# A change to a kernel

A Trainium2 kernel in Tile for eight cores. Each change is traced through the code before it is run; then its result is given, and at the end why.

## The inputs

From the reference program:

~~~python
kernel_name = 'mk_flamingo_gated_d2_seqx_r8_4fc3f5'
~~~

The reference program's inputs, by name, type and shape, before any split over the cores:

~~~text
x: bfloat16 [16, 128, 128]
ctx_1024: bfloat16 [16, 120, 128]
g_xattn: bfloat16 [2]
g_ffn: bfloat16 [2]
L0_xattn_Wq: bfloat16 [128, 128]
L0_xattn_bq: bfloat16 [128]
L0_xattn_Wk: bfloat16 [128, 128]
L0_xattn_bk: bfloat16 [128]
L0_xattn_Wv: bfloat16 [128, 128]
L0_xattn_bv: bfloat16 [128]
L0_xattn_Wo: bfloat16 [128, 128]
L0_xattn_bo: bfloat16 [128]
L0_ffn_norm_scale: bfloat16 [128]
L0_ffn_wg: bfloat16 [128, 16]
L0_ffn_bg: bfloat16 [16]
L0_ffn_w1: bfloat16 [16, 128, 256]
L0_ffn_b1: bfloat16 [16, 256]
L0_ffn_w2: bfloat16 [16, 128, 128]
L0_ffn_b2: bfloat16 [16, 128]
L1_xattn_Wq: bfloat16 [128, 128]
L1_xattn_bq: bfloat16 [128]
L1_xattn_Wk: bfloat16 [128, 128]
L1_xattn_bk: bfloat16 [128]
L1_xattn_Wv: bfloat16 [128, 128]
L1_xattn_bv: bfloat16 [128]
L1_ffn_W_exp: bfloat16 [128, 512]
L1_ffn_b_exp: bfloat16 [512]
L1_ffn_up_weights: bfloat16 [9, 256, 2, 2]
L1_ffn_up_bias: bfloat16 [512]
L1_ffn_down_weights: bfloat16 [9, 256, 2, 2]
L1_ffn_W_con: bfloat16 [512, 128]
L1_ffn_b_con: bfloat16 [128]
L1_ffn_down_bias: bfloat16 [128]
~~~

## The kernel

This version passes the check below.

~~~python
import math
import numpy as np
import ml_dtypes
import concourse.bass as bass
from concourse import mybir
ACTF = mybir.ActivationFunctionType
ALU = mybir.AluOpType
AX = mybir.AxisListType
F32 = mybir.dt.float32
BF16 = mybir.dt.bfloat16
CORES = ("core_a", "core_b", "hbm")
S, M, D, E = 128, 120, 128, 16
EPS = 1e-5
BIG = 3.0e38
def input_shard_spec():
    return {"x": (CORES, None, None), "ctx_1024": (CORES, None, None)}
C_ID = 0
C_MASK = 128
C_EROW = 132
C_N = 136
def _consts():
    c = np.zeros((128, C_N), np.float32)
    p = np.arange(128)
    c[p, C_ID + p] = 1
    for i in range(4):
        c[:, C_MASK + i] = (p % 32) // 8 == i
        c[:, C_EROW + i] = p % 32 == i
    return c.astype(ml_dtypes.bfloat16)
def _sel():
    z = np.zeros((128, 18, 128), np.float32)
    p = np.arange(128)
    for k in range(7):
        lo = 2 ** k
        n, c = p // (2 * lo), p // lo % 2
        if k < 4:
            z[n[c == 0], 2 * k, p[c == 0]] = 1
            z[n[c == 1], 2 * k + 1, p[c == 1]] = 1
        else:
            z[c * 2 ** (6 - k) + n, 4 + k, p] = 1
        z[2 * (p % lo) + c, 11 + k, p] = 1
    return z.reshape(128, 18 * 128).astype(ml_dtypes.bfloat16)
def kernel(tc, ins, outs):
    nc = tc.nc
    out = outs[0]
    cst = nc.inline_tensor(_consts(), name="ctab")
    csel = nc.inline_tensor(_sel(), name="ctab2")
    kclamp = 1.702 * 7.0 / (1.0 + math.exp(-1.702 * 7.0))
    with (
        tc.manual_schedule(),
        tc.tile_pool(name="w", bufs=1) as w,
        tc.tile_pool(name="a", bufs=1) as a,
        tc.tile_pool(name="ps", bufs=1, space=bass.MemoryType.PSUM) as ps,
    ):
        def prep(shape=(128, 512), dt=F32, tag="prep"):
            return ps.tile(list(shape), dt, name=tag, bufs=2 if tag in ("big0", "big1") else 1)
        def small(b, shape=(128, 512), dt=F32):
            return ps.tile(list(shape), dt, name=f"small{b}", bufs=1)
        def big(b, shape=(128, 512)):
            return ps.tile(list(shape), F32, name=f"big{b}", bufs=2)
        def sb(b, shape, dt, name, bufs=1):
            return a.tile(list(shape), dt, name=f"{name}_{b}", bufs=bufs)
        def tile(name, shape, dt=BF16):
            return w.tile(list(shape), dt, name=name)
        def load(t, src, eng=nc.sync):
            eng.dma_start(out=t, in_=src)
        row = lambda n: ins[n].rearrange("(r d) -> r d", d=128)
        colv = lambda n: ins[n].rearrange("(r p) -> p r", p=128)
        x_in = tile("x_in", [128, 2, 128])
        ct = tile("ct", [128, C_N])
        wk, wq, wv, wo = [tile(n, [128, 128]) for n in ("wk", "wq", "wv", "wo")]
        ctx = tile("ctx", [128, 2, 128])
        cols = tile("cols", [128, 14])
        brow = tile("brow", [1, 3, 128])
        gat = tile("gat", [128, 4])
        wg = tile("wg", [128, 16])
        bg = tile("bg", [128, 16])
        w1 = tile("w1", [128, E, 256])
        w2 = tile("w2", [128, E, 128])
        b2 = tile("b2", [16, 128])
        zs = tile("zs", [128, 18, 128])
        ut = tile("ut", [64, 16 * 127])
        dt_ = tile("dt_", [128, 1016])
        uv = tile("uv", [128, 2, 2, 4])
        dv = tile("dv", [128, 2, 2, 4])
        wexp = tile("wexp", [128, 512])
        wcon = tile("wcon", [128, 4, 128])
        wq1, wk1, wv1 = [tile(n, [128, 128]) for n in ("wq1", "wk1", "wv1")]
        brow2 = tile("brow2", [2, 128])
        upw = ins["L1_ffn_up_weights"].rearrange("k q a b -> k (q a b)")
        dnw = ins["L1_ffn_down_weights"].rearrange("k q a b -> k (q a b)")
        uoff = [16 * (2 ** k - 1) for k in range(7)]
        doff = [sum(2 ** (9 - q) for q in range(k)) for k in range(7)]
        w1d = ins["L0_ffn_w1"].rearrange("e h d -> h e d")
        ones = tile("ones", [128, 128])
        nc.vector.memset(ones[:], 1.0)
        hot = tile("hot", [128, 512])
        nc.gpsimd.memset(hot[:], 1.0)
        def heat(n, cols=512, tag="spare"):
            heater = prep((128, 512), F32, tag)
            for _ in range(n):
                nc.tensor.matmul(heater[:, 0:cols], hot[:, 0:128], hot[:, 0:cols], start=True, stop=True)
        load(x_in[:], ins["x"].rearrange("b s d -> s b d"))
        load(ct[:], cst[:, :])
        load(wk[:], ins["L0_xattn_Wk"][:, :])
        load(ctx[:M], ins["ctx_1024"].rearrange("b s d -> s b d"))
        load(wq[:], ins["L0_xattn_Wq"][:, :])
        load(cols[:, 1:2], colv("L0_xattn_bk"))
        load(cols[:, 0:1], colv("L0_xattn_bq"))
        load(wv[:], ins["L0_xattn_Wv"][:, :])
        load(wo[:], ins["L0_xattn_Wo"][:, :])
        load(wk1[:], ins["L1_xattn_Wk"][:, :])
        load(wq1[:], ins["L1_xattn_Wq"][:, :])
        load(cols[:, 4:5], colv("L1_xattn_bk"))
        load(cols[:, 3:4], colv("L1_xattn_bq"))
        load(gat[:, 0:2], ins["g_xattn"].rearrange("(a e) -> a e", a=1).broadcast_to([128, 2]))
        load(gat[:, 2:4], ins["g_ffn"].rearrange("(a e) -> a e", a=1).broadcast_to([128, 2]))
        load(cols[:, 13:14], colv("L0_xattn_bv"))
        load(brow[:, 1], row("L0_xattn_bo"))
        load(wv1[:], ins["L1_xattn_Wv"][:, :])
        load(brow[:, 2], row("L1_xattn_bv"))
        for t in range(2):
            load(uv[:, t], upw[7 + t].rearrange("(n o f) -> o n f", n=2, f=4))
        for t in range(2):
            load(dv[:, t], dnw[7 + t].rearrange("(n o f) -> o n f", n=2, f=4))
        zsd = csel[:, :].rearrange("p (z q) -> p z q", q=128)
        def up_load(k, eng):
            f = 4 * 2 ** k
            nn = 2 ** (6 - k)
            for c in range(2 if k >= 4 else 1):
                load(ut[c * nn:c * nn + nn, uoff[k]:uoff[k] + 4 * f].rearrange("n (j f) -> n j f", j=4)[:, :, 0:f - c],
                     upw[k].rearrange("(j n f) -> n j f", j=4, f=f)[:, :, c:f], eng)
        load(cols[:, 2:3], colv("L0_ffn_norm_scale"))
        b1z = tile("b1z", [128, 256])
        nc.vector.memset(b1z[:], 0.0)
        for c in range(2):
            load(b1z[64 * c:64 * c + 16], ins["L0_ffn_b1"][:, :])
        load(wg[:], ins["L0_ffn_wg"][:, :])
        load(bg[:], ins["L0_ffn_bg"].rearrange("(a e) -> a e", a=1).broadcast_to([128, 16]))
        load(w1[:, 0:4], w1d[:, 0:4])
        load(wexp[:], ins["L1_ffn_W_exp"][:, :])
        load(w1[:, 4:10], w1d[:, 4:10])
        load(zs[0:64, 0:11], zsd[0:64, 0:11])
        for k in (0, 1, 4, 5):
            up_load(k, nc.sync)
        load(w1[:, 10:16], w1d[:, 10:16])
        load(b2[:], ins["L0_ffn_b2"][:, :])
        load(w2[:], ins["L0_ffn_w2"].rearrange("e h d -> h e d"))
        def down_load(k, eng):
            r = 2 ** k
            nn = 2 ** (8 - k)
            load(dt_[0:2 * r, doff[k]:doff[k] + 2 * nn].rearrange("r (n f) -> r n f", n=nn),
                 dnw[k].rearrange("(n r f) -> r n f", n=nn, f=2), eng)
        load(zs[:, 11:18], zsd[:, 11:18])
        for k in range(7):
            down_load(k, nc.sync)
        def late_loads():
            load(cols[:, 9:13], colv("L1_ffn_b_exp"))
            load(wcon[:], ins["L1_ffn_W_con"].rearrange("(j o) d -> o j d", j=4))
            load(cols[:, 5:9], colv("L1_ffn_up_bias"))
            load(brow2[0:1], row("L1_ffn_b_con"))
            load(brow2[1:2], row("L1_ffn_down_bias"))
        mhalf = tile("mhalf", [128, 2], F32)
        nc.vector.memset(mhalf[:], -0.5)
        epsv = tile("epsv", [128, 2], F32)
        nc.vector.memset(epsv[:, 0:1], EPS)
        nc.vector.memset(epsv[:, 1:2], EPS * EPS / (1.0 + EPS))
        onef = tile("onef", [128, 1], F32)
        nc.vector.memset(onef[:], 1.0)
        warm = tile("warm", [128, 4], F32)
        nc.scalar.activation(warm[:, 0:1], mhalf[:, 0:1], ACTF.Exp)
        negm = [[tile(f"negm{b}{h}", [128, 4, 32]) for h in range(2)] for b in range(2)]
        lpad = [tile(f"lpad{b}", [128, 20], F32) for b in range(2)]
        vaug = [tile(f"vaug{b}", [128, E, 9]) for b in range(2)]
        for b in range(2):
            for h in range(2):
                nc.gpsimd.memset(negm[b][h][:], 0.0)
            nc.gpsimd.memset(vaug[b][:], 1.0)
            nc.gpsimd.memset(lpad[b][:], BIG)
        for k in (6, 3):
            up_load(k, nc.gpsimd)
        def transpose(outp, in_, k=128):
            nc.tensor.transpose(outp, in_, ct[:k, C_ID:C_ID + k])
        def ln_stats(b, xt, tag, n=1):
            st = sb(b, [128, 6], F32, "st" + tag)
            mv = sb(b, [128, 2], F32, "mv" + tag)
            v = sb(b, [128, n], F32, "v" + tag)
            nc.vector.bn_stats(st[:], xt)
            nc.vector.bn_aggr(mv[:], st[:])
            nc.vector.tensor_tensor(v[:], mv[:, 1:2].broadcast_to([128, n]), epsv[:, 0:n], ALU.add)
            return mv, v
        def rpow(b, v, tag, n=1):
            r = sb(b, [128, n], F32, "r" + tag)
            nc.gpsimd.tensor_tensor(r[:], v[:], mhalf[:, 0:n], ALU.pow)
            return r
        def center(b, xt, mv, r, tag):
            xn = sb(b, [128, 128], BF16, "xn" + tag)
            nc.vector.tensor_scalar(xn[:], xt, mv[:, 0:1], r, op0=ALU.subtract, op1=ALU.mult)
            return xn
        def tsmall(b, t):
            p = small(b, (128, 128), BF16)
            transpose(p[:], t[:])
            return p
        x1, base, x2, x3 = [None] * 2, [None] * 2, [None] * 2, [None] * 2
        wT = tile("wT", [128, 4, 128])
        vec = tile("vec", [128, 4], F32)
        ctxT = tile("ctxT", [128, 2, M])
        kbd = [tile(f"kbd{b}", [128, 4, M]) for b in range(2)]
        tg = tile("tg", [128, 4], F32)
        mask = ct[:, C_MASK:C_MASK + 4].unsqueeze(2).broadcast_to([128, 4, M])
        mv, v, r1, xn1, xnT, qT = [None] * 2, [None] * 2, [None] * 2, [None] * 2, [None] * 2, [None] * 2
        for b in range(2):
            mv[b], v[b] = ln_stats(b, x_in[:, b], "1")
            r1[b] = rpow(b, v[b], "1")
        heat(6, 512)
        pw = prep((128, 128), BF16)
        transpose(pw[:], wk[:])
        nc.vector.tensor_copy(wT[:, 0], pw[:])
        for b in range(2):
            xn1[b] = center(b, x_in[:, b], mv[b], r1[b][:], "1")
        pc = prep((128, 2, 128), BF16, "big1")
        for b in range(2):
            nc.tensor.transpose(pc[:, b, 0:M], ctx[:M, b], ct[:M, C_ID:C_ID + M])
        nc.scalar.copy(ctxT[:], pc[:, :, 0:M])
        p = tsmall(0, xn1[0])
        xnT[0] = sb(0, [128, 128], BF16, "xnT")
        nc.scalar.copy(xnT[0][:], p[:])
        pw = prep((128, 128), BF16)
        transpose(pw[:], wq[:])
        nc.scalar.copy(wT[:, 1], pw[:])
        pk = prep((128, 2, M), F32, "big1")
        nc.tensor.matmul(pk[:], wT[:, 0], ctxT[:], start=True, stop=True)
        p = tsmall(1, xn1[1])
        xnT[1] = sb(1, [128, 128], BF16, "xnT")
        nc.scalar.copy(xnT[1][:], p[:])
        nc.vector.tensor_copy(vec[:, 0:2], cols[:, 0:2])
        nc.vector.tensor_scalar(vec[:, 3:4], cols[:, 0:1], 8.0 ** -0.5, None, op0=ALU.mult)
        nc.vector.scalar_tensor_tensor(kbd[0][:], pk[:, 0].unsqueeze(1).broadcast_to([128, 4, M]), vec[:, 1:2], mask,
                                       op0=ALU.add, op1=ALU.mult)
        kT1 = tile("kT1", [128, M])
        def query_mm(b):
            pq = small(b, (128, 128))
            nc.tensor.matmul(pq[:], wT[:, 1], xnT[b][:], start=True, stop=True)
            return pq
        def query(b, pq):
            qT[b] = sb(b, [128, 128], BF16, "qT")
            if b == 0:
                nc.scalar.activation(qT[b][:], pq[:], ACTF.Identity, bias=vec[:, 3:4], scale=8.0 ** -0.5)
            else:
                nc.vector.tensor_scalar(qT[b][:], pq[:], vec[:, 0:1], 8.0 ** -0.5, op0=ALU.add, op1=ALU.mult)
        def keys1():
            nc.scalar.activation(kT1[:], pk[:, 1], ACTF.Identity, bias=vec[:, 1:2])
            up_load(2, nc.gpsimd)
            nc.gpsimd.tensor_tensor(kbd[1][:], kT1[:].unsqueeze(1).broadcast_to([128, 4, M]), mask, ALU.mult)
        def max_mm(b, j, tag):
            rr = slice(32 * j, 32 * j + 32)
            s1 = prep((128, 4, M), F32, tag)
            nc.tensor.matmul(s1[:].rearrange("p i k -> p (i k)"), qT[b][rr], kbd[b][rr].rearrange("p i k -> p (i k)"),
                             start=True, stop=True)
            return s1
        def max_red(b, j, s1):
            nc.vector.tensor_reduce(negm[b][j // 2][:, j, 0:4], s1[:], axis=AX.X, op=ALU.max, negate=True)
        nT, pT = [None] * 2, [None] * 2
        def max_t(b, h):
            pn = small(0, (128, 128), BF16)
            transpose(pn[:], negm[b][h][:].rearrange("p j c -> p (j c)"))
            return pn
        def max_c(b, h, pn, eng):
            if h == 0:
                nT[b] = sb(b, [128, 128], BF16, "nT")
                pT[b] = sb(b, [128, 4, 4, 128], BF16, "pT")
            rr = slice(64 * h, 64 * h + 64)
            (nc.scalar.copy if eng else nc.vector.tensor_copy)(nT[b][rr], pn[rr])
        def heat_in(t, n, cols=512):
            for _ in range(n):
                nc.tensor.matmul(t[:, 0:cols], hot[:, 0:128], hot[:, 0:cols], start=True, stop=True)
        def prob_t(tags, n):
            s2 = [prep((128, 512), F32, t) for t in tags]
            heat_in(s2[0], n)
            return s2
        def prob_mm(b, js, s2):
            for i in range(4):
                for j, s in zip(js, s2):
                    rr = slice(32 * j, 32 * j + 32)
                    o = s[:M, i * 128:i * 128 + 128]
                    nc.tensor.matmul(o, kbd[b][rr, i], qT[b][rr], start=True, stop=False)
                    nc.tensor.matmul(o, ct[rr, C_EROW + i:C_EROW + i + 1].broadcast_to([32, M]), nT[b][rr],
                                     start=False, stop=True)
        def prob_exp(b, j, s):
            nc.scalar.activation(pT[b][:M, j].rearrange("p i q -> p (i q)"), s[:M], ACTF.Exp)
        po = [None] * 2
        def pv_mm(b, hs):
            if hs[0] == 0:
                po[b] = prep((128, E, 9), F32, ("prep", "spare")[b])
            for h in hs:
                nc.tensor.matmul(po[b][:, h], pT[b][:M, h // 4, h % 4], vaug[b][:M, h], start=True, stop=True)
        obs = [None] * 2
        def attn_o(b):
            rec = sb(b, [128, E], F32, "rec")
            nc.vector.reciprocal(rec[:], po[b][:, :, 8])
            ob = obs[b] = sb(b, [128, E, 8], BF16, "ob")
            nc.vector.tensor_tensor(ob[:], po[b][:, :, 0:8], rec[:].unsqueeze(2).broadcast_to([128, E, 8]), ALU.mult)
        def attn_w1(b):
            pot = small(b, (128, 128), BF16)
            transpose(pot[:], obs[b][:].rearrange("p h d -> p (h d)"))
            return pot
        def attn_b(b, px):
            nc.tensor.matmul(px[:, 0:128], cols[:, 13:14].broadcast_to([128, 128]), wT[:, 3], start=True, stop=False)
            nc.tensor.matmul(px[:, 0:128], ones[0:1, 0:128], brow[:, 1], start=False, stop=False)
        def attn_w2(b, pot, px):
            oT = sb(b, [128, 128], BF16, "oT")
            nc.vector.tensor_copy(oT[:], pot[:])
            nc.tensor.matmul(px[:, 0:128], oT[:], wT[:, 3], start=False, stop=True)
        def attn_x(b, px):
            x1[b] = tile(f"x1_{b}", [128, 128], F32)
            nc.vector.scalar_tensor_tensor(x1[b][:], px[:, 0:128], tg[:, 0:1], x_in[:, b], op0=ALU.mult, op1=ALU.add)
        ident4 = ct[:, C_ID:C_ID + 128].unsqueeze(1).broadcast_to([128, 4, 128])
        cu = tile("cu", [128, 2, 2, 2, 2])
        cd = tile("cd", [128, 2, 2, 2, 2])
        dgu = tile("dgu", [128, 4, 4, 128])
        dgd = tile("dgd", [128, 4, 4, 128])
        def diag_u(j, eng):
            eng.tensor_tensor(dgu[:, j], ident4,
                              cu[:, j // 2, j % 2].rearrange("p a b -> p (a b)").unsqueeze(2).broadcast_to([128, 4, 128]),
                              ALU.mult)
        def diag_d(i, eng):
            eng.tensor_tensor(dgd[:, i], ident4,
                              cd[:, i // 2, i % 2].rearrange("p a b -> p (a b)").unsqueeze(2).broadcast_to([128, 4, 128]),
                              ALU.mult)
        def coef_up():
            for j1 in range(2):
                for j0 in range(2):
                    nc.gpsimd.tensor_tensor(
                        cu[:, j1, j0],
                        uv[:, 1].rearrange("p i0 (i1 c) -> p c i1 i0", c=2)[:, j1],
                        uv[:, 0].rearrange("p n (i0 c) -> p n c i0", c=2)[:, j1, j0].unsqueeze(1).broadcast_to([128, 2, 2]),
                        ALU.mult)
        fu = [None, None]
        fuo = [8 * (2 ** k - 1) for k in range(7)]
        fus = tile("fus", [128, 1016])
        def sel_up(ks):
            if ks[0] == 0:
                fu[0], fu[1] = bank((128, 504)), bank()
            for k in ks:
                nn, lo = 2 ** (6 - k), 2 ** k
                dst = fu[1][:, 0:512] if k == 6 else fu[0][:, fuo[k]:fuo[k] + 8 * lo]
                if k >= 4:
                    src = ut[0:2 * nn, uoff[k]:uoff[k] + 16 * lo].rearrange("n (j r w c) -> n c j w r", j=4, w=2, c=2)
                    nc.tensor.matmul(dst.rearrange("p (j w r) -> p j w r", j=4, w=2), zs[0:2 * nn, 4 + k], src[:, 0],
                                     start=True, stop=True)
                    continue
                src = ut[0:nn, uoff[k]:uoff[k] + 16 * lo].rearrange("n (j r w c) -> n c j w r", j=4, w=2, c=2)
                for c in range(2):
                    nc.tensor.matmul(dst.rearrange("p (j w r) -> p j w r", j=4, w=2), zs[0:nn, 2 * k + c], src[:, c],
                                     start=(c == 0), stop=(c == 1))
        xn2T = [tile(f"xn2T{b}", [128, 128]) for b in range(2)]
        gT = [tile(f"gT{b}", [16, 128]) for b in range(2)]
        gbc = [tile(f"gbc{b}", [128, E, 128]) for b in range(2)]
        mv2, r2 = [None] * 2, [None] * 2
        b2s = tile("b2s", [16, 128])
        def moe_const():
            nc.vector.tensor_scalar(vec[:, 2:3], cols[:, 2:3], (1.0 + EPS) ** -0.5, None, op0=ALU.mult)
            nc.vector.tensor_scalar(tgs[:], tg[:, 2:3], gscale, None, op0=ALU.mult)
            b1o = b1z[64:80, 1:256:2]
            nc.vector.tensor_scalar(b1o, b1o, 1.0, None, op0=ALU.add)
        v2s = [None] * 2
        def ln2_ops(b):
            st = sb(b, [128, 6], F32, "st2")
            mv2[b] = sb(b, [128, 2], F32, "mv2")
            v2 = v2s[b] = sb(b, [128, 2], F32, "v2")
            r2[b] = sb(b, [128, 2], F32, "r2")
            nc.vector.bn_stats(st[:], x1[b][:])
            yield
            nc.vector.bn_aggr(mv2[b][:], st[:])
            yield
            nc.vector.tensor_tensor(v2[:], mv2[b][:, 1:2].broadcast_to([128, 2]), epsv[:], ALU.add)
            nc.gpsimd.tensor_tensor(r2[b][:, 1:2], v2[:, 1:2], mhalf[:, 0:1], ALU.pow)
        def ln2_a(b):
            for _ in ln2_ops(b):
                pass
            return v2s[b]
        def ln2_p(b, v2):
            nc.gpsimd.tensor_tensor(r2[b][:, 0:1], v2[:, 0:1], mhalf[:, 0:1], ALU.pow)
        def ln2_b(b):
            xn = center(b, x1[b][:], mv2[b], r2[b][:, 1:2], "2")
            return tsmall(b, xn)
        def ln2_c(b, p, eng):
            if eng:
                nc.scalar.activation(xn2T[b][:], p[:], ACTF.Copy, scale=vec[:, 2:3])
            else:
                nc.vector.tensor_scalar(xn2T[b][:], p[:], vec[:, 2:3], None, op0=ALU.mult)
        nmx, sel, th = [None] * 2, [None] * 2, [None] * 2
        def router_l(b):
            pl = small(b, (128, 16))
            nc.tensor.matmul(pl[:], xn2T[b][:], wg[:], start=True, stop=True)
            return pl
        mx = [None] * 2
        def router_a(b, pl):
            lp = lpad[b]
            nc.vector.tensor_tensor(lp[:, 0:16], pl[:], bg[:], ALU.add)
            yield
            mx[b] = sb(b, [128, 8], F32, "mx")
            nc.vector.max(mx[b][:], lp[:])
            yield
            nmx[b] = sb(b, [128, 1], F32, "nmx")
            nc.vector.tensor_scalar(nmx[b][:], mx[b][:, 4:5], -0.5, None, op0=ALU.mult)
        def router_s(b):
            lp = lpad[b]
            rep = sb(b, [128, 20], F32, "rep")
            nc.vector.match_replace(rep[:], mx[b][:], lp[:], -BIG)
            sel[b] = sb(b, [128, 16], F32, "sel")
            nc.vector.tensor_tensor(sel[b][:], rep[:, 0:16], lp[:, 0:16], ALU.not_equal)
        def router_t(b):
            th[b] = sb(b, [128, 16], F32, "th")
            nc.scalar.activation(th[b][:], lpad[b][:, 0:16], ACTF.Tanh, bias=nmx[b][:], scale=0.5)
        def router_c(b, pg):
            nc.vector.tensor_copy(gT[b][:], pg[:])
            e0, n = 8 * b, 16 - 8 * b
            gscr = nc.dram_tensor(f"gscr{b}", [n, 128], BF16)
            nc.sync.dma_start(out=gscr[:, :], in_=gT[b][e0:16])
            if b == 0:
                late_loads()
            nc.sync.dma_start(out=gbc[b][:, e0:16],
                              in_=gscr[:, :].rearrange("(a e) t -> a e t", a=1).broadcast_to([128, n, 128]))
        def gate_bc(b, q):
            gp = bank((128, 4, 128))
            for ei in range(4):
                e = 4 * q + ei
                nc.tensor.matmul(gp[:, ei], gbs[b][:, e:e + 1].broadcast_to([128, 128]), ct[:, C_ID:C_ID + 128],
                                 start=True, stop=True)
            return gp
        def gate_cp(b, q, gp):
            nc.scalar.copy(gbc[b][:, 4 * q:4 * q + 4], gp[:])
        def ffn_base(b):
            ln2_p(b, v2s[b])
            k = sb(b, [128, 3], F32, "bk")
            nc.gpsimd.tensor_tensor(k[:, 0:1], r2[b][:, 0:1], tg[:, 2:3], ALU.mult)
            nc.gpsimd.tensor_tensor(k[:, 1:2], k[:, 0:1], onef[:], ALU.add)
            nc.gpsimd.tensor_tensor(k[:, 2:3], k[:, 0:1], mv2[b][:, 0:1], ALU.mult)
            base[b] = tile(f"base{b}", [128, 128], F32)
            nc.gpsimd.tensor_scalar(base[b][:], x1[b][:], k[:, 1:2], k[:, 2:3], op0=ALU.mult, op1=ALU.subtract)
        py, vs = [None] * 2, [[None] * 4 for _ in range(2)]
        hs, sas, ubs = {}, {}, {}
        cycle = ["big1", "big1", "spare", "prep", "big0", "big0"]
        turn = [0]
        def bank(shape=(128, 512), dt=F32):
            turn[0] += 1
            return prep(shape, dt, cycle[(turn[0] - 1) % 6])
        def h_bias(b, q):
            hs[b, q] = [bank(), bank()]
            for c, h in enumerate(hs[b, q]):
                o = C_ID + 64 * c + 4 * q
                nc.tensor.matmul(h[:], b1z[64 * c:64 * c + 64, c:256:2],
                                 ct[64 * c:64 * c + 64, o:o + 4].unsqueeze(2).broadcast_to([64, 4, 128]),
                                 start=True, stop=False)
        def h_mm(b, q, c):
            for ei in range(4):
                nc.tensor.matmul(hs[b, q][c][:, ei * 128:ei * 128 + 128], w1[:, 4 * q + ei, c:256:2], xn2T[b][:],
                                 start=False, stop=(ei == 3))
        def h_all(b, q):
            h_bias(b, q)
            for c in range(2):
                h_mm(b, q, c)
        lscale = kclamp / 8.0
        gscale = 1.0 / (1.702 * lscale)
        tgs = tile("tgs", [128, 1], F32)
        def silu(b, q):
            sas[b, q] = sb(b, [128, 2, 512], BF16, "sa", 4)
            nc.scalar.activation(sas[b, q][:, 0], hs[b, q][0][:], ACTF.Silu, scale=1.702)
        def lin(b, q):
            nc.scalar.activation(sas[b, q][:, 1], hs[b, q][1][:], ACTF.Copy, scale=lscale)
        def glu_ops(b, q):
            cl = sb(b, [128, 2, 512], BF16, "cl", 2)
            nc.vector.tensor_scalar(cl[:], sas[b, q][:], -6.0 * lscale, kclamp, op0=ALU.max, op1=ALU.min)
            yield
            yield
            vs[b][q] = sb(b, [128, 512], BF16, "v", 4)
            nc.vector.tensor_tensor(vs[b][q][:], cl[:, 0], cl[:, 1], ALU.mult)
        def glu(b, q):
            for _ in glu_ops(b, q):
                pass
        def moe_y0(b):
            py[b] = small(b, (128, 128))
            nc.tensor.matmul(py[b][:], gT[b][:], b2s[:], start=True, stop=False)
        ss = {}
        def moe_s(b, q, eng=nc.vector):
            ss[b, q] = sb(b, [128, 512], BF16, "s", 4)
            eng.tensor_tensor(ss[b, q][:], vs[b][q][:], gbc[b][:, 4 * q:4 * q + 4].rearrange("p e t -> p (e t)"), ALU.mult)
        def moe_y(b, q, last=False):
            for ei in range(4):
                nc.tensor.matmul(py[b][:], ss[b, q][:, ei * 128:ei * 128 + 128], w2[:, 4 * q + ei],
                                 start=False, stop=(last and ei == 3))
        def moe_x(b):
            x2[b] = tile(f"x2_{b}", [128, 128])
            nc.vector.scalar_tensor_tensor(x2[b][:], py[b][:], tgs[:], base[b][:], op0=ALU.mult, op1=ALU.add)
        gcur = [None]
        def path_up(ks):
            for k in ks:
                lo = 2 ** k
                t = tile(f"g{k}", [128, 4, 2, lo])
                g = fus[:, 0:8].rearrange("p (j l) -> p j l", j=4) if k == 1 else gcur[0]
                nc.gpsimd.tensor_tensor(
                    t[:], fus[:, fuo[k]:fuo[k] + 8 * lo].rearrange("p (j w l) -> p j w l", j=4, w=2),
                    g.unsqueeze(2).broadcast_to([128, 4, 2, lo]), ALU.mult)
                gcur[0] = t[:].rearrange("p j w l -> p j (w l)")
        gbs = [None] * 2
        def router_ops(b):
            dn = sb(b, [128, 16], F32, "dn")
            nc.vector.tensor_scalar(dn[:], th[b][:], -1.0, 1.0, op0=ALU.mult, op1=ALU.add)
            nu = sb(b, [128, 16], F32, "nu")
            nc.vector.scalar_tensor_tensor(nu[:], th[b][:], 1.0, sel[b][:], op0=ALU.add, op1=ALU.mult)
            rd = sb(b, [128, 16], F32, "rd")
            nc.vector.reciprocal(rd[:], dn[:])
            yield
            gs = sb(b, [128, 16], F32, "gs")
            sm = sb(b, [128, 1], F32, "sm")
            nc.vector.scalar_tensor_tensor(gs[:], nu[:], 1.0, rd[:], op0=ALU.mult, op1=ALU.mult, accum_out=sm[:])
            yield
            rs = sb(b, [128, 1], F32, "rs")
            nc.vector.reciprocal(rs[:], sm[:])
            yield
            gbs[b] = sb(b, [128, 16], BF16, "gb")
            nc.vector.tensor_scalar(gbs[b][:], gs[:], rs[:], None, op0=ALU.mult)
        def weave(*gens):
            gens = list(gens)
            while gens:
                for g in list(gens):
                    if next(g, gens) is gens:
                        gens.remove(g)
        def router_b2(b):
            pg = small(b, (16, 128), BF16)
            transpose(pg[:], gbs[b][:])
            return pg
        def h_group(b, q):
            h_all(b, q)
            silu(b, q)
            lin(b, q)
        k1 = tile("k1", [128, 2, M])
        cq = tile("cq", [128, 2, M], F32)
        wqc = tile("wqc", [128, 128])
        wqm = tile("wqm", [128, 1], F32)
        wqj = tile("wqj", [128, 128])
        v1 = tile("v1", [128, 2, 128])
        AT = tile("AT", [128, 128])
        kq = tile("kq", [128, 1], F32)
        kqb = tile("kqb", [128, 1])
        wv1T = tile("wv1T", [128, 128])
        def l1_center():
            nc.scalar.activation(wqj[:], wq1[:], ACTF.Copy, scale=-1.0 / 128, accum_out=wqm[:])
            nc.scalar.activation(wqc[:], wq1[:], ACTF.Identity, bias=wqm[:])
        def l1_kv_mm():
            ps_ = small(1, (128, 132))
            pa, pb = ps_[:, 0:128], ps_[:, 128:132]
            nc.tensor.matmul(pa, wk1[:], wqc[:], start=True, stop=True)
            nc.tensor.matmul(pb[:, 0:1], wqc[:], cols[:, 4:5], start=True, stop=True)
            nc.tensor.matmul(pb[:, 1:2], wk1[:], cols[:, 3:4], start=True, stop=True)
            return pa, pb
        def l1_kv_cp(p, part):
            pa, pb = p
            if part == 0:
                nc.vector.tensor_copy(AT[:], pa)
                return
            if part == 2:
                nc.vector.tensor_copy(wv1T[:], wvt[0][:])
                return
            nc.vector.tensor_copy(kq[:], pb[:, 0:1])
            nc.vector.tensor_copy(kqb[:], pb[:, 1:2])
        wvt = []
        def l1_kv_t():
            pvt = small(0, (128, 128), BF16)
            transpose(pvt[:], wv1[:])
            wvt.append(pvt)
        def l1_k_mm():
            pk1 = prep((128, 2, 256), F32, "big0")
            nc.tensor.matmul(pk1[:, 0, 0:2 * M], AT[:], ctxT[:].rearrange("p b k -> p (b k)"), start=True, stop=True)
            nc.tensor.matmul(pk1[:, 1, 0:2 * M], kqb[:].broadcast_to([128, 128]),
                             ctxT[:].rearrange("p b k -> p (b k)"), start=True, stop=True)
            nc.scalar.activation(k1[:].rearrange("p b k -> p (b k)"), pk1[:, 0, 0:2 * M], ACTF.Identity, bias=kq[:])
            nc.scalar.copy(cq[:].rearrange("p b k -> p (b k)"), pk1[:, 1, 0:2 * M])
        def l1_v_mm():
            pv1 = prep((128, 2, 128), F32, "big0")
            for b in range(2):
                nc.tensor.matmul(pv1[:M, b], ones[0:1, 0:M], brow[:, 2], start=True, stop=False)
                nc.tensor.matmul(pv1[:M, b], ctxT[:, b], wv1T[:], start=False, stop=True)
            return pv1
        fds = tile("fds", [128, 1016])
        fdo = [sum(2 ** (9 - q) for q in range(k)) for k in range(7)]
        def sel_down():
            fd = [bank((128, 512)), bank((128, 504))]
            for k in range(7):
                r, nn = 2 ** k, 2 ** (8 - k)
                dst = fd[0][:, 0:512] if k == 0 else fd[1][:, fdo[k] - 512:fdo[k] - 512 + 2 * nn]
                nc.tensor.matmul(dst, zs[0:2 * r, 11 + k], dt_[0:2 * r, doff[k]:doff[k] + 2 * nn], start=True, stop=True)
            return fd
        hcur = [fds[:, fdo[6]:fdo[6] + 8]]
        def path_down(ks):
            for k in ks:
                nn = 2 ** (8 - k)
                t = tile(f"h{k}", [128, nn, 2])
                nc.gpsimd.tensor_tensor(
                    t[:], fds[:, fdo[k]:fdo[k] + 2 * nn].rearrange("p (n c) -> p n c", c=2),
                    hcur[0].unsqueeze(2).broadcast_to([128, nn, 2]), ALU.mult)
                hcur[0] = t[:].rearrange("p n c -> p (n c)")
        def coef_down():
            d7 = dv[:, 0].rearrange("p n (w c) -> p w n c", w=2)
            d8 = dv[:, 1].rearrange("p n (w c) -> p w n c", w=2)
            for i1 in range(2):
                nc.gpsimd.tensor_tensor(cd[:, i1], d7, d8[:, i1].unsqueeze(3).broadcast_to([128, 2, 2, 2]), ALU.mult)
        wup = tile("wup", [128, 4, 128])
        wdn = tile("wdn", [128, 4, 128])
        ubias = tile("ubias", [128, 4])
        wexpT = tile("wexpT", [128, 4, 128])
        PT = tile("PT", [128, 4, 128])
        wc = tile("wc", [128, 4, 128])
        gb_ = tile("gb_", [128, 4], F32)
        pet = [None]
        def fold_up_t_mm():
            pe = pet[0] = prep((128, 4, 128), BF16, "prep")
            for j in range(4):
                transpose(pe[:, j], wexp[:, j * 128:j * 128 + 128])
        def fold_up_a():
            pp_ = bank((128, 4, 128))
            pgb = bank((128, 4))
            for j in range(4):
                nc.tensor.matmul(pp_[:, j], gcur[0][:, j], wexpT[:, j], start=True, stop=True)
                nc.tensor.matmul(pgb[:, j:j + 1], gcur[0][:, j], cols[:, 9 + j:10 + j], start=True, stop=True)
            return pp_, pgb
        def fold_up_b(js):
            if js[0] == 0:
                pwu[0] = bank()
            for j in js:
                nc.tensor.matmul(pwu[0][:], PT[:, j], dgu[:, j].rearrange("p i o -> p (i o)"),
                                 start=(j == 0), stop=(j == 3))
        def fold_up_c():
            tb = tile("tb", [128, 4, 4], F32)
            nc.gpsimd.tensor_tensor(tb[:], cu[:].rearrange("p a b c d -> p (c d) (a b)"),
                                    gb_[:].unsqueeze(1).broadcast_to([128, 4, 4]), ALU.mult)
            t1 = tile("tb1", [128, 4, 2], F32)
            nc.gpsimd.tensor_tensor(t1[:], tb[:, :, 0:2], tb[:, :, 2:4], ALU.add)
            t2 = tile("tb2", [128, 4], F32)
            nc.gpsimd.tensor_tensor(t2[:], t1[:, :, 0], t1[:, :, 1], ALU.add)
            nc.gpsimd.tensor_tensor(ubias[:], t2[:], cols[:, 5:9], ALU.add)
        pwc, pwu = [None], [None]
        def fold_down_a(js):
            if js[0] == 0:
                pwc[0] = prep((128, 4, 128), F32, 'big1')
            for j in js:
                for i in range(4):
                    nc.tensor.matmul(pwc[0][:, j], dgd[:, i, j], wcon[:, i], start=(i == 0), stop=(i == 3))
        def fold_down_b():
            pwd = bank((128, 4, 128))
            h = hcur[0].rearrange("p (j i) -> p j i", j=4)
            for j in range(4):
                nc.tensor.matmul(pwd[:, j], h[:, j], wc[:, j], start=True, stop=True)
            return pwd
        B2 = range(2)
        st3 = [None] * 2
        psc, pr, ssum = [None] * 2, [None] * 2, [None] * 2
        st4 = [None] * 2
        def l1_scores(b, xT):
            psc[b] = small(b, (128, M))
            nc.tensor.matmul(psc[b][:], xT[:], k1[:, b], start=True, stop=True)
        def l1_xT(b, p):
            xT = sb(b, [128, 128], BF16, "xT3")
            nc.vector.tensor_copy(xT[:], p[:])
            return xT
        def l1_stats(b):
            st = sb(b, [128, 6], F32, "st3")
            nc.vector.bn_stats(st[:], x2[b][:])
            yield
            mv = sb(b, [128, 2], F32, "mv3")
            nc.vector.bn_aggr(mv[:], st[:])
            yield
            vs3[b] = mv
        vs3 = [None] * 2
        def l1_r(b):
            ln = sb(b, [128, 1], F32, "ln3")
            nc.scalar.activation(ln[:], vs3[b][:, 1:2], ACTF.Ln, bias=epsv[:, 0:1])
            st3[b] = sb(b, [128, 1], F32, "r3")
            nc.scalar.activation(st3[b][:], ln[:], ACTF.Exp, scale=-0.5)
        scr, nm1 = [None] * 2, [None] * 2
        def l1_sc(b):
            scr[b] = sb(b, [128, M], F32, "scr")
            nc.vector.scalar_tensor_tensor(scr[b][:], psc[b][:], st3[b][:], cq[:, b], op0=ALU.mult, op1=ALU.add)
            yield
            nm1[b] = sb(b, [128, 1], F32, "nm")
            nc.vector.tensor_reduce(nm1[b][:], scr[b][:], axis=AX.X, op=ALU.max, negate=True)
        def l1_exp(b):
            pr[b] = sb(b, [128, M], BF16, "pr")
            ssum[b] = sb(b, [128, 1], F32, "ssum")
            nc.scalar.activation(pr[b][:], scr[b][:], ACTF.Exp, bias=nm1[b][:], accum_out=ssum[b][:])
        def l1_out_t(b):
            pp = small(b, (128, 128), BF16)
            transpose(pp[:M], pr[b][:])
            return pp
        prT, rg1 = [None] * 2, [None] * 2
        def l1_prT(b, pp):
            prT[b] = sb(b, [128, 128], BF16, "prT")
            nc.vector.tensor_copy(prT[b][:M], pp[:M])
        def l1_rg(b):
            rg1[b] = sb(b, [128, 1], F32, "rg")
            nc.vector.reciprocal(rg1[b][:], ssum[b][:])
        def l1_out_mm(b):
            pos = small(b, (128, 128))
            nc.tensor.matmul(pos[:], prT[b][:M], v1[:M, b], start=True, stop=True)
            return pos
        mv4, v4 = [None] * 2, [None] * 2
        def l1_x(b, pos):
            x3[b] = tile(f"x3_{b}", [128, 128], F32)
            nc.vector.scalar_tensor_tensor(x3[b][:], pos[:], rg1[b][:], x2[b][:], op0=ALU.mult, op1=ALU.add)
            yield
            st = sb(b, [128, 6], F32, "st4")
            nc.vector.bn_stats(st[:], x3[b][:])
            yield
            mv4[b] = sb(b, [128, 2], F32, "mv4")
            nc.vector.bn_aggr(mv4[b][:], st[:])
            yield
            v4[b] = sb(b, [128, 1], F32, "v4")
            nc.vector.tensor_tensor(v4[b][:], mv4[b][:, 1:2], epsv[:, 0:1], ALU.add)
        def l1_r4(b):
            st4[b] = rpow(b, v4[b], "4")
        every = [tile(f"every{b}", [128, 8, 128]) for b in B2]
        mine = [tile(f"mine{b}", [128, 128]) for b in B2]
        ubT = tile("ubT", [128, 128])
        nc.gpsimd.memset(ubT[:], 0.0)
        ph, gl = [None] * 2, [None] * 2
        def ffn_bias():
            pu = bank((4, 128), BF16)
            transpose(pu[:], ubias[:])
            return pu
        def ffn_up0(b):
            ph[b] = bank()
            nc.tensor.matmul(ph[b][:], ubT[:], ct[:, C_ID:C_ID + 4].unsqueeze(2).broadcast_to([128, 4, 128]),
                             start=True, stop=False)
        def ffn_n(b):
            return center(b, x3[b][:], mv4[b], st4[b][:], "4")
        def ffn_xT(b, p):
            xT = sb(b, [128, 128], BF16, "xT4")
            nc.vector.tensor_copy(xT[:], p[:])
            return xT
        def ffn_up(b, xT):
            for i in range(4):
                nc.tensor.matmul(ph[b][:, i * 128:i * 128 + 128], wup[:, i], xT[:], start=False, stop=(i == 3))
        def ffn_gelu(b):
            gl[b] = sb(b, [128, 4, 128], BF16, "gl")
            nc.scalar.activation(gl[b][:].rearrange("p i t -> p (i t)"), ph[b][:], ACTF.Gelu)
        def ffn_down_mm(b):
            pf = small(b, (128, 128))
            nc.tensor.matmul(pf[:], ones[0:2, 0:128], brow2[:], start=True, stop=False)
            for i in range(4):
                nc.tensor.matmul(pf[:], gl[b][:, i], wdn[:, i], start=False, stop=(i == 3))
            return pf
        def ffn_down_x(b, pf):
            nc.vector.scalar_tensor_tensor(mine[b][:], pf[:], tg[:, 3:4], x3[b][:], op0=ALU.mult, op1=ALU.add)
        pq0 = query_mm(0)
        query(0, pq0)
        pq1 = query_mm(1)
        keys1()
        query(1, pq1)
        s = {}
        for j, t in enumerate(("big0", "big0", "big1", "big1")):
            s[0, j] = max_mm(0, j, t)
        max_red(0, 0, s[0, 0])
        max_red(0, 1, s[0, 1])
        pw = prep((128, 2, 128), BF16)
        transpose(pw[:, 0], wv[:])
        transpose(pw[:, 1], wo[:])
        nc.scalar.copy(wT[:, 2:4], pw[:])
        heat(2, 512, "small1")
        s[1, 0] = max_mm(1, 0, "big0")
        pv = small(1, (128, 2, 128))
        for b in range(2):
            nc.tensor.matmul(pv[:M, b], ctxT[:, b], wT[:, 2], start=True, stop=True)
        l1_center()
        pn = max_t(0, 0)
        max_c(0, 0, pn, 1)
        max_red(0, 2, s[0, 2])
        e0 = prob_t(("spare", "prep"), 1)
        s[1, 1] = max_mm(1, 1, "big0")
        for b in range(2):
            nc.scalar.copy(vaug[b][:M, :, 0:8], pv[:M, b].rearrange("p (h d) -> p h d", d=8))
        nc.scalar.activation(tg[:], gat[:], ACTF.Tanh)
        prob_mm(0, (0, 1), e0)
        max_red(0, 3, s[0, 3])
        s[1, 2] = max_mm(1, 2, "big1")
        prob_exp(0, 0, e0[0])
        max_red(1, 0, s[1, 0])
        pn = max_t(0, 1)
        s[1, 3] = max_mm(1, 3, "big1")
        e0 += prob_t(("small1", "big0"), 1)
        max_c(0, 1, pn, 1)
        prob_exp(0, 1, e0[1])
        prob_mm(0, (2, 3), e0[2:])
        max_red(1, 1, s[1, 1])
        pn = max_t(1, 0)
        e1 = prob_t(("spare", "big0"), 1)
        heat_in(e1[0], 1, 256)
        max_red(1, 2, s[1, 2])
        max_c(1, 0, pn, 0)
        prob_exp(0, 2, e0[2])
        prob_mm(1, (0, 1), e1)
        max_red(1, 3, s[1, 3])
        prob_exp(0, 3, e0[3])
        pn = max_t(1, 1)
        e1 += prob_t(("big1", "big1"), 1)
        max_c(1, 1, pn, 0)
        prob_exp(1, 0, e1[0])
        pv_mm(0, range(16))
        prob_exp(1, 1, e1[1])
        prob_mm(1, (2, 3), e1[2:])
        attn_o(0)
        px0 = prep((128, 512), F32, "big0")
        pot0 = attn_w1(0)
        prob_exp(1, 2, e1[2])
        prob_exp(1, 3, e1[3])
        attn_b(0, px0)
        pa = l1_kv_mm()
        attn_w2(0, pot0, px0)
        nc.scalar.activation(warm[:, 1:2], mhalf[:, 0:1], ACTF.Silu)
        attn_x(0, px0)
        l1_kv_t()
        heat(3, 512, "prep")
        coef_up()
        for j in range(4):
            diag_u(j, nc.gpsimd)
        coef_down()
        v20 = ln2_ops(0)
        next(v20)
        l1_kv_cp(pa, 0)
        next(v20)
        l1_kv_cp(pa, 1)
        next(v20, 0)
        l1_kv_cp(pa, 2)
        l1_k_mm()
        heat(1, 256, "prep")
        pv_mm(1, range(16))
        diag_d(0, nc.gpsimd)
        moe_const()
        turn[0] = 0
        fold_up_t_mm()
        nc.scalar.copy(wexpT[:], pet[0][:])
        px1 = prep((128, 512), F32, "big0")
        attn_b(1, px1)
        p = ln2_b(0)
        h_bias(0, 0)
        attn_o(1)
        ln2_c(0, p, 0)
        diag_d(1, nc.gpsimd)
        diag_d(2, nc.gpsimd)
        pot1 = attn_w1(1)
        h_mm(0, 0, 0)
        silu(0, 0)
        h_mm(0, 0, 1)
        lin(0, 0)
        pl0 = router_l(0)
        attn_w2(1, pot1, px1)
        pv1 = l1_v_mm()
        attn_x(1, px1)
        weave(router_a(0, pl0), ln2_ops(1))
        nc.scalar.activation(v1[:M], pv1[:M], ACTF.Copy, scale=tg[:M, 1:2])
        router_t(0)
        router_s(0)
        h_group(0, 1)
        sel_up(range(6))
        g = router_ops(0)
        next(g)
        p = ln2_b(1)
        ln2_c(1, p, 1)
        nc.scalar.copy(fus[:, 0:504], fu[0][:])
        ffn_base(0)
        diag_d(3, nc.gpsimd)
        weave(g, glu_ops(0, 0))
        nc.vector.tensor_scalar(b2s[:], b2[:], 1.0 / gscale, None, op0=ALU.mult)
        h_bias(0, 2)
        h_mm(0, 2, 0)
        pg0 = router_b2(0)
        h_mm(0, 2, 1)
        pl1 = router_l(1)
        sel_up((6,))
        silu(0, 2)
        lin(0, 2)
        router_c(0, pg0)
        weave(router_a(1, pl1))
        nc.scalar.copy(fus[:, 504:1016], fu[1][:])
        router_t(1)
        router_s(1)
        path_up(range(1, 7))
        h_group(0, 3)
        weave(router_ops(1), glu_ops(0, 1))
        h_group(1, 0)
        glu(0, 2)
        h_bias(1, 1)
        pg1 = router_b2(1)
        h_mm(1, 1, 0)
        h_mm(1, 1, 1)
        router_c(1, pg1)
        ffn_base(1)
        glu(0, 3)
        silu(1, 1)
        lin(1, 1)
        glu(1, 0)
        h_group(1, 2)
        glu(1, 1)
        h_group(1, 3)
        moe_s(0, 1, nc.gpsimd)
        moe_s(0, 0, nc.gpsimd)
        gp0 = gate_bc(1, 0)
        gp1 = gate_bc(1, 1)
        glu(1, 2)
        gate_cp(1, 0, gp0)
        gate_cp(1, 1, gp1)
        fd = sel_down()
        nc.scalar.copy(fds[:, 512:1016], fd[1][:])
        nc.scalar.copy(fds[:, 0:512], fd[0][:])
        glu(1, 3)
        pp_, pgb = fold_up_a()
        nc.scalar.copy(gb_[:], pgb[:])
        nc.scalar.copy(PT[:], pp_[:])
        nc.scalar.preload_act_table_set("natural_log_exp_and_others")
        moe_y0(0)
        moe_y(0, 1)
        moe_y0(1)
        fold_down_a((0,))
        for q in (2, 3):
            moe_s(0, q)
            moe_y(0, q)
        moe_s(1, 0)
        moe_y(0, 0, True)
        moe_s(1, 1)
        path_down((5, 4, 3, 2, 1))
        moe_s(1, 2)
        moe_y(1, 0)
        moe_x(0)
        moe_s(1, 3)
        moe_y(1, 1)
        g = l1_stats(0)
        moe_y(1, 2)
        p = tsmall(0, x2[0])
        fold_down_a((1,))
        next(g)
        next(g)
        xT0 = l1_xT(0, p)
        next(g, 0)
        moe_y(1, 3, True)
        path_down((0,))
        l1_r(0)
        l1_scores(0, xT0)
        moe_x(1)
        fold_down_a((2, 3))
        p = tsmall(1, x2[1])
        nc.scalar.copy(wc[:], pwc[0][:])
        g = l1_stats(1)
        next(g)
        g0 = l1_sc(0)
        next(g0)
        next(g)
        weave(g0)
        xT1 = l1_xT(1, p)
        l1_scores(1, xT1)
        next(g, 0)
        l1_r(1)
        l1_exp(0)
        fold_up_b((0, 1))
        fold_up_b((2, 3))
        pwd = fold_down_b()
        fold_up_c()
        weave(l1_sc(1))
        l1_exp(1)
        nc.scalar.copy(wup[:].rearrange("p j o -> p (j o)"), pwu[0][:])
        nc.scalar.copy(wdn[:], pwd[:])
        heat(1, 512, cycle[turn[0] % 6])
        pp0 = l1_out_t(0)
        heat(1, 256, cycle[turn[0] % 6])
        l1_prT(0, pp0)
        l1_rg(0)
        pos0 = l1_out_mm(0)
        pp1 = l1_out_t(1)
        pu = ffn_bias()
        heat(1, 512, cycle[turn[0] % 6])
        g0 = l1_x(0, pos0)
        next(g0)
        l1_prT(1, pp1)
        l1_rg(1)
        pos1 = l1_out_mm(1)
        next(g0)
        nc.scalar.copy(ubT[0:4], pu[:])
        nc.scalar.activation(warm[:, 3:4], mhalf[:, 0:1], ACTF.Gelu)
        next(g0)
        g = l1_x(1, pos1)
        next(g)
        weave(g0)
        l1_r4(0)
        ffn_up0(0)
        ffn_up0(1)
        heat(1, 512, cycle[turn[0] % 6])
        next(g)
        next(g)
        weave(g)
        l1_r4(1)
        heat(1, 512, cycle[turn[0] % 6])
        xn40 = ffn_n(0)
        p = tsmall(0, xn40)
        heat(1, 256, cycle[turn[0] % 6])
        xT0 = ffn_xT(0, p)
        ffn_up(0, xT0)
        ffn_gelu(0)
        xn41 = ffn_n(1)
        p = tsmall(1, xn41)
        xT1 = ffn_xT(1, p)
        heat(1, 256, cycle[turn[0] % 6])
        ffn_up(1, xT1)
        ffn_gelu(1)
        pf0 = ffn_down_mm(0)
        ffn_down_x(0, pf0)
        pf1 = ffn_down_mm(1)
        ffn_down_x(1, pf1)
        od = out.rearrange("(r t) (u v) d -> t r u (v d)", t=2, v=8)
        with tc.collective(replica_groups=[list(range(8))], shared_outs=[every[0][:], every[1][:]], sems=2) as cc:
            incs = []
            for b in B2:
                incs.append(cc.remote_dma_broadcast_einops(every[b][:], mine[b][:], remote_sem=cc.sems[b],
                                                           repeat="R (u v) f -> S (R u) v f", sizes={"v": 8}))
            for b in B2:
                cc.wait_inc(cc.sems[b], incs[b], acquire=[every[b][:]])
        for b in B2:
            nc.sync.dma_start(out=od[b], in_=every[b][:].rearrange("p v d -> p (v d)"))
~~~

## The check

Each version is built for the chip and then run in the instruction-level simulator with its race detector on. The run must end, and the outputs must be finite and agree with the reference within bounds. A version can fail by a data race, a semaphore race, a deadlock, NaN or inf, wrong values, a read of memory that it has not written, or a refusal by the build. The simulator fills memory that was never written with NaN and refuses most reads of bytes that still belong to an earlier tile. Tile gives a tile its slot at its first write; tiles of one tag take their slots in the order in which the code first writes them, while other ready work may be reordered; a deadlock over slots is found when the kernel is built.

## Change 1, to the kernel above

~~~diff
--- before.py
+++ after.py
@@ -724,7 +724,7 @@
         nc.gpsimd.memset(ubT[:], 0.0)
         ph, gl = [None] * 2, [None] * 2
         def ffn_bias():
-            pu = bank((4, 128), BF16)
+            pu = prep((4, 128), BF16, 'big0')
             transpose(pu[:], ubias[:])
             return pu
         def ffn_up0(b):
@@ -935,19 +935,19 @@
         g = l1_stats(0)
         moe_y(1, 2)
         p = tsmall(0, x2[0])
-        fold_down_a((1,))
+        moe_y(1, 3, True)
         next(g)
         next(g)
         xT0 = l1_xT(0, p)
         next(g, 0)
-        moe_y(1, 3, True)
         path_down((0,))
+        fold_up_c()
         l1_r(0)
+        fold_down_a((1,))
         l1_scores(0, xT0)
         moe_x(1)
         fold_down_a((2, 3))
         p = tsmall(1, x2[1])
-        nc.scalar.copy(wc[:], pwc[0][:])
         g = l1_stats(1)
         next(g)
         g0 = l1_sc(0)
@@ -960,30 +960,29 @@
         l1_r(1)
         l1_exp(0)
         fold_up_b((0, 1))
+        pp0 = l1_out_t(0)
         fold_up_b((2, 3))
-        pwd = fold_down_b()
-        fold_up_c()
         weave(l1_sc(1))
         l1_exp(1)
-        nc.scalar.copy(wup[:].rearrange("p j o -> p (j o)"), pwu[0][:])
-        nc.scalar.copy(wdn[:], pwd[:])
-        heat(1, 512, cycle[turn[0] % 6])
-        pp0 = l1_out_t(0)
-        heat(1, 256, cycle[turn[0] % 6])
+        pu = ffn_bias()
         l1_prT(0, pp0)
         l1_rg(0)
+        nc.scalar.copy(ubT[0:4], pu[:])
+        nc.scalar.copy(wup[:].rearrange("p j o -> p (j o)"), pwu[0][:])
         pos0 = l1_out_mm(0)
         pp1 = l1_out_t(1)
-        pu = ffn_bias()
-        heat(1, 512, cycle[turn[0] % 6])
+        nc.scalar.copy(wc[:], pwc[0][:])
         g0 = l1_x(0, pos0)
         next(g0)
         l1_prT(1, pp1)
         l1_rg(1)
+        heat(1, 256, "prep")
         pos1 = l1_out_mm(1)
+        nc.scalar.activation(warm[:, 3:4], mhalf[:, 0:1], ACTF.Gelu)
         next(g0)
-        nc.scalar.copy(ubT[0:4], pu[:])
-        nc.scalar.activation(warm[:, 3:4], mhalf[:, 0:1], ACTF.Gelu)
+        turn[0] = 0
+        pwd = fold_down_b()
+        nc.scalar.copy(wdn[:], pwd[:])
         next(g0)
         g = l1_x(1, pos1)
         next(g)
~~~

### Trace

1. Hunks in order.
 - `ffn_bias`: `pu` changes from `bank((4, 128), BF16)` to tag big0, so the `turn` count loses one.
 - Second hunk: `moe_y(1, 3, True)` goes earlier, `fold_up_c()` goes earlier, `fold_down_a((1,))` goes after `l1_r(0)`, and the `wc` copy leaves this place (tags small0, small1, big1; tiles `ubias`, `wc`).
 - Third hunk: `l1_out_t(0)` goes between the two `fold_up_b` calls. `ffn_bias`, the `ubT`, `wup`, `wc` and `wdn` copies and `fold_down_b` are reordered. Three cycling heats go, one "prep" heat arrives, and `turn[0] = 0` precedes `fold_down_b`.

2. Bank count. After the earlier `turn[0] = 0`, the calls take: h(0,0) 2, h(0,1) 4, `sel_up` 6, h(0,2) 8, h(0,3) 10, h(1,0) 12, h(1,1) 14, h(1,2) 16, h(1,3) 18, gates 20, `sel_down` 22, `fold_up_a` 24. `pwu` has index 24, 24 % 6 = 0, so big1. Before the change `pwd` was index 25 (big1), `pu` 26 (spare), and `ph` 27 and 28 (prep, big0). Now, after the reset, `pwd` is index 0 (big1), `ph[0]` index 1 (big1), `ph[1]` index 2 (spare).

3. Does big1, with two slots, ever hold three live tiles? The order of first writes is gp0, gp1 (indices 18, 19), `pwc`, `pwu`, `pwd`, `ph[0]`. The gate tiles are freed by `gate_cp`. `pwc` and `pwu` then hold both slots. `pwd` needs one of them back, and `nc.scalar.copy(wc[:], pwc[0][:])` now stands after `l1_out_t(1)` but still ahead of `fold_down_b`. `ph[0]` needs the other back, and the `wup` copy too stands earlier on ScalarE.

4. Can that `wc` copy wait in a ring? ScalarE runs `l1_exp(0)`, `l1_exp(1)`, the `ubT` copy, the `wup` copy, the `wc` copy, the Gelu warm-up, the `wdn` copy. The `ubT` copy needs the `pu` transpose, which needs `ubias` from GpSimd. `wup` needs `fold_up_b((2, 3))`. `wc` needs `fold_down_a((2, 3))`, long issued on TensorE. TensorE needs `l1_exp(0)` for `pp0`, and that precedes these copies. Nothing points backward.

5. big0: `pp_` and `pgb` (indices 22, 23) are read by the `PT` and `gb_` copies before `pu` is first written. Later nothing takes big0, because the heats after `ffn_up0` use `cycle[3]`, which is prep. Spare last held `fd[0]` (index 20), read by the `fds[:, 0:512]` copy, so `ph[1]` finds it free. Prep held `fd[1]`, also copied; after that only unread heaters use it.

6. small0: the order is py[0], tsmall(0), `psc[0]`, `pp0`, `pos0`. `psc[0]` is read by `l1_sc(0)`, whose `next(g0)` and `weave(g0)` come before the moved transpose. `pr[0]` is written by `l1_exp(0)`, the line before `fold_up_b((0, 1))`. `l1_prT(0, pp0)` frees the slot for `pos0`. small1: `psc[1]` is read in `weave(l1_sc(1))` before `pp1`, and `l1_prT(1, pp1)` precedes `pos1`. Both chains run forward.

7. Accumulation: does the `pp0` transpose inside the `pwu` group disturb it? The Trainium skill's PSUM page states that a 1- or 2-byte transpose clears bits of its bank, and that a zero region is one bank. `pp0` sits in small0 and `pwu` in big1. `fold_down_a` opens and closes each `j` in turn (`start=(i == 0), stop=(i == 3)`), so j=1 starting later only clears bits of finished columns, whose data stays.

8. `moe_y(1, 3, True)`: `ss[1, 3]` comes from `moe_s(1, 3)`, traced earlier, and `moe_x(1)` still follows. `py[1]` is opened by `moe_y0(1)` with its start. It closes in order.

9. `fold_up_c` earlier: it reads `cu` (`coef_up`), `gb_` (copied before the table preload) and `cols[:, 5:9]` (`late_loads`). `tb`, `tb1`, `tb2` are single tiles written once. All its writers precede it; operands are SBUF, legal for GpSimd. `ffn_bias` reads `ubias` later.

10. `fold_down_b` uses `hcur[0]`, which after `path_down((0,))` is h0 of 512 elements, matching `"p (j i) -> p j i", j=4`. `wc` was written in step 4. `wdn` is written before `ffn_down_mm`, `wup` before `ffn_up`, `ubT[0:4]` before `ffn_up0`, with the memset of `ubT` earlier still.

11. Generators: `l1_x(0)` has three yields; `next(g0)` occurs after `l1_out_mm(0)`, after the warm-up and after `wdn`, then `weave(g0)`. So `v4[0]` exists at `l1_r4(0)`. Copies after the Gelu warm-up are safe: the Trainium skill's ScalarE page puts copy in every table set.

12. Weighing: no fault is met. The riskiest access is `pwd` taking a big1 slot after `pwc` and `pwu` held both, closed by the `wup` and `wc` copies being issued before `fold_down_b`; next is `ph[0]`, closed by the same copies. The forecast is a pass.

Verdict before the run: it passes the check (chance of passing: 92 in 100).

### Result

The version passed the check.

## Why change 1 passed

A near version deadlocked:

~~~text
concourse.bass_interp.DeadlockException: Deadlock detected!
Tile big1_1036 (needed by I-1037, InstMatmult from kernel.py::182) is waiting for a slot of tag 'big1' (without tag= or offset=, a tile's tag is its name) of pool 'ps' (bufs=2); all of that tag's slots are held by big1_1022, big1_907.
If the tiles on a line above must be live at the same time, raise bufs= for their tag or give some of them another tag.
Core 0, ins I-1042, InstTensorCopy from kernel.py::970 deadlocked waiting for instruction I-1037, InstMatmult from kernel.py::182 to complete in instruction I-1042
[cut]
~~~

From that version to this one:

~~~diff
--- before.py
+++ after.py
@@ -725,5 +725,5 @@
         ph, gl = [None] * 2, [None] * 2
         def ffn_bias():
-            pu = bank((4, 128), BF16)
+            pu = prep((4, 128), BF16, 'big0')
             transpose(pu[:], ubias[:])
             return pu
@@ -977,8 +977,9 @@
         l1_prT(1, pp1)
         l1_rg(1)
-        heat(1, 256, cycle[turn[0] % 6])
+        heat(1, 256, "prep")
         pos1 = l1_out_mm(1)
         nc.scalar.activation(warm[:, 3:4], mhalf[:, 0:1], ACTF.Gelu)
         next(g0)
+        turn[0] = 0
         pwd = fold_down_b()
         nc.scalar.copy(wdn[:], pwd[:])
~~~

The fragile place is the `pu` tile. In the near version `pu` takes index 25 of the bank count, right after `pwu` at 24. With `bank(...)`, 25 % 6 = 1 gives big1. There `pwc` and `pwu` already hold both slots.

ScalarE issues the `ubT` copy, then `wup`, then `wc`. The first needs `pu`; only the other two free big1. So the cycle is: `pu` waits for a slot, the slot waits for the `wup` or `wc` copy, and these stand behind the `ubT` copy that waits for `pu`.

The message matches. `big1_1036` is wanted by matmul I-1037, likely `pu`'s transpose, and `big1_1022` and `big1_907` are likely `pwu` and `pwc`. I-1042 is at line 970, which by counting back from the second hunk's header is the `ubT` copy.

`prep((4, 128), BF16, 'big0')` breaks it. big0 last held `pp_` and `pgb`, whose reads, the `PT` and `gb_` copies, stand far earlier on ScalarE.

In the kernel before the change `pwd` was index 25 and `pu` index 26, in spare, and the `wup` copy came before `pu`.

The deciding rule, that a tile waits for a slot of its tag while all of that tag's slots are held, comes from the message; that the `wup` and `wc` copies are the last uses of the two holders here comes from the code.

On a chip. No chip run of this version is shown, and a pass in the simulator leaves that open.

The trace in hindsight. The forecast was right. Steps 2 to 5 decided it: the recount gives `pwu` 24, `pwd` 0, `ph` 1 and 2 after the reset, and the ScalarE order in step 4 with big0 free in step 5 leaves no ring. The trace ranked `pwd` as the riskiest access; the near run points rather at `pu`, whose slot step 5 had closed by the `PT` and `gb_` copies. The pass settles the slot doubts of steps 3 to 6.

To carry over. When copies on an in-order engine are reordered around tiles taken from a rotating tag list, recount which tag each tile gets. Then check that the copies freeing its slot do not stand behind a copy that needs the tile.
